# A change to a kernel

A Trainium2 kernel in raw Bass. Each change is traced through the code before it is run; then its result is given, and at the end why.

## The inputs

The reference program's inputs, by name, type and shape:

~~~text
x: float32 [3125, 256]
src: int32 [50000]
dst: int32 [50000]
edge_type_2: int32 [50000]
edge_weight: float32 [50000]
L0_gnn_W_src: float32 [256, 256]
L0_gnn_W_dst: float32 [256, 256]
L0_gnn_att_src: float32 [2, 8, 32]
L0_gnn_att_dst: float32 [2, 8, 32]
L0_gnn_bias: float32 [256]
L0_gnn_ln1_g: float32 [256]
L0_gnn_ln1_b: float32 [256]
L0_gnn_ln2_g: float32 [256]
L0_gnn_ln2_b: float32 [256]
L0_gnn_ffn_W1: float32 [1024, 256]
L0_gnn_ffn_b1: float32 [1024]
L0_gnn_ffn_W2: float32 [256, 1024]
L0_gnn_ffn_b2: float32 [256]
L0_ffn_gate_w: float32 [256, 16]
L0_ffn_gate_b: float32 [16]
L0_ffn_w1: float32 [16, 256, 512]
L0_ffn_b1: float32 [16, 512]
L0_ffn_w2: float32 [16, 512, 256]
L0_ffn_b2: float32 [16, 256]
L0_ffn_gamma: float32 [256]
L0_ffn_beta: float32 [256]
~~~

## The kernel

This version passes the check below. Parts that the changes do not touch are left out, as marked.

~~~python
import concourse.bass as bass
from concourse import mybir
from contextlib import ExitStack
P = 128
N_NODES = 3125
BLOCKS = -(-N_NODES // P)
ROWS = BLOCKS * P
N_EDGES = 50000
EDGE_TILES = -(-N_EDGES // P)
D = 256
KD = D // P
H, C = 8, 32
# ... lines 13 to 15 left out
EXPERTS, FE = 16, 512
KE = FE // P
EPS = 1e-5
LOT = 8
LOTS = 4
STEP = LOTS * LOT
CHUNKS = P // H
PER_CHUNK = -(-(EDGE_TILES + BLOCKS) // CHUNKS)
SLOTS = CHUNKS * PER_CHUNK
STEPS = SLOTS // STEP
SLOT_GROUPS = -(-SLOTS // P)
SCAN = PER_CHUNK * P
# ... lines 28 to 34 stand in the diff
bf16 = mybir.dt.bfloat16
u32 = mybir.dt.uint32
i32 = mybir.dt.int32
ALU = mybir.AluOpType
ACT = mybir.ActivationFunctionType
AX = mybir.AxisListType.X
def take(eng, sem, n=1):
    eng.wait_ge(sem, n)
    eng.sem_inc(sem, -n)
class Chain:
    def __init__(self, eng, sem):
        self.eng, self.sem, self.n = eng, sem, 0
    def __call__(self, ins):
        ins.then_inc(self.sem, 1)
        self.n += 1
        self.eng.wait_ge(self.sem, self.n)
    def also(self, ins):
        ins.then_inc(self.sem, 1)
        self.n += 1
    def close(self):
        self.eng.wait_ge(self.sem, self.n)
        self.eng.sem_inc(self.sem, -self.n)
        self.n = 0
def numbers(nc, eng, row, most):
    _, got = nc.values_load_multi_w_load_instructions(
        row, engines=[eng.engine], min_val=0, max_val=most,
        skip_runtime_bounds_check_because="the numbers are clamped on the chip when they are made")
    return got
def build(nc, a, out, scratch, stages=9):
    ctx = ExitStack()
    with ctx:
        def sem(name):
            return ctx.enter_context(nc.semaphore(name))
        def sb(name, shape, dt=fp32):
            return ctx.enter_context(nc.sbuf_tensor(name, shape, dt))
        banks = [ctx.enter_context(nc.psum_tensor(f"bank{i}", [P, 512], fp32)) for i in range(8)]
        ident = sb("ident", [P, P])
        ones = sb("ones", [P, P])
        before = sb("before", [P, P])
        lane = sb("lane", [P, P])
        part = sb("part", [P, 1])
        heads = sb("heads", [P, KD, H])
        arena = sb("arena", [P, 44000])
        def at(off, *dims, dt=fp32):
            n = 1
            for d in dims:
                n *= d
            assert off + n <= 44000, (off, n)
            v = arena[:, off:off + n]
            if dt != fp32:
                v = v.bitcast(dt)
            if len(dims) == 2:
                v = v.rearrange("p (a b) -> p a b", b=dims[1])
            elif len(dims) == 3:
                v = v.rearrange("p (a b c) -> p a b c", b=dims[1], c=dims[2])
            return v
# ... lines 91 to 93 left out
        dve_step = sem("dve_step")
# ... lines 95 to 97 left out
        PW = D + 4 * H
# ... lines 99 to 106 left out
        stats = at(o, BLOCKS, 6); o += BLOCKS * 6
        mean = at(o, BLOCKS); o += BLOCKS
        rstd = at(o, BLOCKS); o += BLOCKS
        tmp1 = at(o, BLOCKS); o += BLOCKS
# ... lines 111 to 130 left out
        def stats_to_scales(v, link, st, mn, rs, t, n_out):
            link(v.tensor_tensor(mn, st[:, :, 1], st[:, :, 4], ALU.add))
            link(v.tensor_tensor(t, st[:, :, 1], st[:, :, 4], ALU.subtract))
            link(v.tensor_scalar(mn, mn, 0.5, None, ALU.mult))
            link(v.tensor_tensor(t, t, t, ALU.mult))
            link(v.tensor_tensor(rs, st[:, :, 2], st[:, :, 5], ALU.add))
            link(v.tensor_scalar(rs, rs, 1.0 / D, EPS, ALU.mult, ALU.add))
            return v.scalar_tensor_tensor(out=rs, in0=t, scalar=0.25, in1=rs, op0=ALU.mult, op1=ALU.add)
        with nc.Block() as block:
            @block.sync
            def _(sp):
# ... lines 142 to 147 left out
                sp.dma_start(scratch["xs"].rearrange("(t p) d -> p t d", p=P), xs).then_inc(s_store, 16)
                sp.dma_start(scratch["xln"].rearrange("(t p) d -> p t d", p=P), xb).then_inc(s_store, 16)
                sp.dma_start(scratch["s"].rearrange("(t p) d -> p t d", p=P), sd[:, :, 0:2 * H]).then_inc(s_store, 16)
                sp.wait_ge(s_store, 48)
            @block.gpsimd
            def _(g):
# ... lines 154 to 162 left out
                link.also(g.affine_select(out=ident[:, :], in_=ident[:, :], compare_op=ALU.not_equal, fill=1.0,
                                          base=0, pattern=[[-1, P]], channel_multiplier=1))
                link.also(g.affine_select(out=before[:, :], in_=before[:, :], compare_op=ALU.is_gt, fill=0.0,
                                          base=0, pattern=[[1, P]], channel_multiplier=-1))
                link(g.affine_select(out=heads[:, :, :], in_=heads[:, :, :], compare_op=ALU.is_ge, fill=0.0,
                                     base=0, pattern=[[P, KD], [-C, H]], channel_multiplier=1))
                link(g.affine_select(out=heads[:, :, :], in_=heads[:, :, :], compare_op=ALU.is_ge, fill=0.0,
                                     base=C - 1, pattern=[[-P, KD], [C, H]], channel_multiplier=-1))
                link.close()
                g.sem_inc(s_const, 1)
            @block.vector
            def _(v):
# ... lines 175 to 181 left out
                v.sem_inc(s_attm, 1)
# ... lines 183 to 185 left out
                v.wait_ge(dve_step, link.n)
                stats_to_scales(v, link, stats, mean, rstd, tmp1, 1).then_inc(s_var, 1)
                v.wait_ge(s_v, 1)
                v.tensor_copy(wv[:, :, D:], banks[7][:, 0:KD * 4 * H].rearrange("p (k n) -> p k n", k=KD)).then_inc(s_vc, 1)
# ... lines 190 to 192 left out
                v.sem_inc(s_xlfree, GROUP)
                with v.Fori(0, BLOCKS // GROUP) as g:
                    for j in range(GROUP):
                        b = bass.ds(g * GROUP + j, 1)
                        take(v, s_xlfree)
                        v.tensor_scalar(xl[:, j, :], xb[:, b, :], mean[:, b], rstd[:, b],
                                        ALU.subtract, ALU.mult).then_inc(s_xl, 1)
# ... lines 200 to 208 left out
                v.sem_inc(s_tab, 1)
            @block.scalar
            def _(s):
                s.wait_ge(s_var, 1)
                s.activation(rstd, rstd, ACT.Sqrt).then_inc(s_std, 1)
                def turned_copy(j):
                    take(s, s_tr)
                    s.activation(xt[:, j, :, :], turn_slot(j), ACT.Copy).then_inc(s_xt, 1)
                def projected_copy(g, j):
                    take(s, s_pj)
                    s.activation(proj[:, bass.ds(g * GROUP + j, 1), :], banks[3 + j][:, 0:PW], ACT.Copy).then_inc(s_pjfree, 1)
# ... lines 220 to 226 left out
                s.sem_inc(s_projd, 1)
            @block.tensor
            def _(pe):
                pe.wait_ge(s_attm, 1)
                for m in range(KD):
                    for w, (wt, c0) in enumerate(((wsrc, 0), (wdst, T))):
                        for k in range(KD):
                            last = pe.matmul(banks[7][:, m * 4 * H + w * 2 * H: m * 4 * H + (w + 1) * 2 * H],
# ... lines 235 to 239 left out
                def turn(j):
                    take(pe, s_xl)
                    for k in range(KD):
                        last = pe.transpose(turn_slot(j)[:, k, :], xl[:, j, k * P:(k + 1) * P], ident[:, :])
                    last.then_inc(s_tr, 1)
                def project(j):
# ... lines 246 to 248 left out
                    for k in range(KD):
                        last = pe.matmul(banks[3 + j][:, 0:PW], xt[:, j, k, :], wv[:, k, :], start=(k == 0), stop=(k == KD - 1))
# ... lines 251 to 442 left out
                def turned_copy(h):
                    for q in range(2):
                        take(s, s_hott)
                        s.activation(hotT[:, h % 2, q * 512:(q + 1) * 512], banks[2 * (h % 2) + q][:, :], ACT.Copy).then_inc(s_hotc, 1)
# ... lines 447 to 455 left out
                def turn(h):
                    take(pe, s_hot)
                    for q in range(2):
                        for j in range(4):
                            last = pe.transpose(banks[2 * (h % 2) + q][:, j * P:(j + 1) * P],
                                                hot[:, h % 2, (4 * q + j) * P:(4 * q + j + 1) * P], ident[:, :])
                        last.then_inc(s_hott, 1)
# ... lines 463 to 505 left out
        with nc.Block() as block:
# ... lines 507 to 587 left out
            def _(pe):
                with pe.Fori(0, PER_CHUNK // 2) as i:
                    for u in range(2):
                        take(pe, s_pack)
                        for w in range(2):
                            last = pe.transpose(banks[u][:, w * P:(w + 1) * P], pack[:, u, w, :], ident[:, :])
# ... lines 594 to 617 left out
        with nc.Block() as block:
# ... lines 619 to 641 left out
            def _(v):
# ... lines 643 to 647 left out
                def weigh(i, h):
# ... lines 649 to 652 left out
                    rows = xg[:, h * LOT:(h + 1) * LOT, 0:D].rearrange("p s (h c) -> p s h c", c=C)
# ... lines 654 to 659 left out
                def add(h, blocks):
                    for j in range(LOT):
# ... lines 662 to 667 left out
                        if j % HB == HB - 1:
                            v.wait_ge(dve_step, link.n)
                            v.sem_inc(s_partfree, 1)
# ... lines 671 to 696 left out
        x1 = at(2 * BLOCKS * D, BLOCKS, D)
        x0 = at(3 * BLOCKS * D, BLOCKS, D)
        o = 4 * BLOCKS * D
        stats = at(o, BLOCKS, 6); o += BLOCKS * 6
        mean = at(o, BLOCKS); o += BLOCKS
        rstd = at(o, BLOCKS); o += BLOCKS
        tmp1 = at(o, BLOCKS); o += BLOCKS
# ... lines 704 to 734 left out
        def spread(vec):
            return vec.unsqueeze(1).to_broadcast([P, BLOCKS, D])
        def all_stats(v, link, rows):
            for b in range(BLOCKS):
                link.also(v.bn_stats(stats[:, b, :], rows[:, b, :]))
            v.wait_ge(dve_step, link.n)
            return stats_to_scales(v, link, stats, mean, rstd, tmp1, 1)
        half = GT // 2
        with nc.Block() as block:
            @block.sync
            def _(sp):
                sp.dma_start(h1, scratch["xs"].rearrange("(t p) d -> p t d", p=P)).then_inc(s_nin, 16)
                sp.dma_start(xln, scratch["xln"].rearrange("(t p) d -> p t d", p=P)).then_inc(s_nin, 16)
# ... lines 748 to 751 left out
                sp.dma_start(scratch["x1"].rearrange("(t p) d -> p t d", p=P), x1).then_inc(s_x1st, 16)
                sp.wait_ge(s_xn, 1)
                sp.dma_start(scratch["xn"].rearrange("(t p) d -> p t d", p=P), h1).then_inc(s_x1st, 16)
                sp.wait_ge(s_x1st, 32)
            @block.scalar
            def _(s):
                for n in range(6):
                    s.dma_start(vecs[:, n, :], a["vecs"][n:n + 1, :].to_broadcast([P, D])).then_inc(s_fw, 16)
                s.dma_start(fb1, a["ffn_b1"]).then_inc(s_fw, 16)
                s.wait_ge(s_var1, 1)
                s.activation(rstd, rstd, ACT.Sqrt).then_inc(s_std1, 1)
                s.wait_ge(s_fw, 16 * 9)
                with s.Fori(0, BLOCKS // GROUP) as i:
                    for q in range(3):
                        take(s, s_ft)
                        n = min(4, KD * GROUP - 4 * q)
                        s.activation(fturn[:, 4 * q:4 * q + n, :], banks[q][:, 0:n * P].rearrange("p (n e) -> p n e", e=P),
                                     ACT.Copy).then_inc(s_ftc, 1)
                    for f in range(KF):
                        for u in range(2):
                            take(s, s_up)
                            s.activation(fmid[:, f, u * half:(u + 1) * half], banks[3 + u][:, 0:half], ACT.Gelu,
                                         bias=fb1[:, f:f + 1]).then_inc(s_gelu, 1)
                s.wait_ge(s_var2, 1)
                s.activation(rstd, rstd, ACT.Sqrt).then_inc(s_std2, 1)
                s.wait_ge(s_var3, 1)
                s.activation(rstd, rstd, ACT.Sqrt).then_inc(s_std3, 1)
            @block.vector
            def _(v):
# ... lines 781 to 803 left out
                v.sem_inc(s_downfree, 2)
                with v.Fori(0, BLOCKS // GROUP) as i:
# ... lines 806 to 808 left out
                    v.wait_ge(dve_step, link.n)
                    link(v.tensor_tensor(hs, hs, vecs[:, 1, :].unsqueeze(1).to_broadcast([P, GROUP, D]), ALU.mult))
                    link(v.tensor_tensor(hs, hs, vecs[:, 2, :].unsqueeze(1).to_broadcast([P, GROUP, D]), ALU.add))
                    v.sem_inc(s_hs, 1)
                    for j in range(GROUP):
                        take(v, s_down)
                        link(v.tensor_tensor(x1[:, bass.ds(i * GROUP + j, 1), :], banks[5 + j % 2][:, 0:D], hs[:, j, :], ALU.add))
                        v.sem_inc(s_downfree, 1)
                    link.close()
                link(v.tensor_tensor(x1, x1, spread(vecs[:, 5, :]), ALU.add))
                all_stats(v, link, x1).then_inc(s_var2, 1)
                v.wait_ge(s_std2, 1)
                link(v.reciprocal(rstd, rstd))
                for b in range(BLOCKS):
                    link.also(v.tensor_scalar(x1[:, b, :], x1[:, b, :], mean[:, b:b + 1], rstd[:, b:b + 1], ALU.subtract, ALU.mult))
                v.wait_ge(dve_step, link.n)
                link(v.tensor_tensor(x1, x1, spread(vecs[:, 3, :]), ALU.mult))
                link(v.tensor_tensor(x1, x1, spread(vecs[:, 4, :]), ALU.add))
                link(v.tensor_tensor(x1, x1, x0, ALU.add))
                v.sem_inc(s_x1, 1)
                all_stats(v, link, x1).then_inc(s_var3, 1)
                v.wait_ge(s_std3, 1)
                link(v.reciprocal(rstd, rstd))
                for b in range(BLOCKS):
                    link.also(v.tensor_scalar(h1[:, b, :], x1[:, b, :], mean[:, b:b + 1], rstd[:, b:b + 1], ALU.subtract, ALU.mult))
                link.close()
                v.sem_inc(s_xn, 1)
            @block.tensor
            def _(pe):
                pe.wait_ge(s_fw, 16 * 9)
                with pe.Fori(0, BLOCKS // GROUP) as i:
                    take(pe, s_hs)
                    for n in range(KD * GROUP):
                        k, j = divmod(n, GROUP)
                        last = pe.transpose(banks[n // 4][:, n % 4 * P:(n % 4 + 1) * P], hs[:, j, k * P:(k + 1) * P], ident[:, :])
                        if n % 4 == 3 or n == KD * GROUP - 1:
                            last.then_inc(s_ft, 1)
                    take(pe, s_ftc, 3)
                    turned_in = fturn.rearrange("p (k j) e -> p k (j e)", k=KD)
                    for f in range(KF):
                        for u in range(2):
                            if f >= 1:
                                take(pe, s_gelu)
                            for k in range(KD):
                                last = pe.matmul(banks[3 + u][:, 0:half], fw1[:, k, f * P:(f + 1) * P],
                                                 turned_in[:, k, u * half:(u + 1) * half], start=(k == 0), stop=(k == KD - 1))
                            last.then_inc(s_up, 1)
                    take(pe, s_gelu, 2)
                    for j in range(GROUP):
                        take(pe, s_downfree)
                        for f in range(KF):
                            last = pe.matmul(banks[5 + j % 2][:, 0:D], fmid[:, f, j * P:(j + 1) * P], fw2[:, f, :],
                                             start=(f == 0), stop=(f == KF - 1))
                        last.then_inc(s_down, 1)
        if stages == 6:
            return
        xn = at(0, BLOCKS, D)
# ... lines 866 to 899 stand in the diff
        s_e2 = sem("second_difference_ready")
        s_e2x = sem("second_exponential_ready")
        s_chosen = sem("choices_ready")
# ... lines 903 to 923 stand in the diff
                g.wait_ge(s_scat, 16 * ASSIGN)
# ... lines 925 to 937 stand in the diff
                for b in range(BLOCKS):
                    link.also(v.max_index(topi[:, b, :], top[:, b, :], logits[:, b, :]))
                link(v.tensor_tensor(mixw[:, 1, :], top[:, :, 1], top[:, :, 0], ALU.subtract))
                v.sem_inc(s_e2, 1)
                link.also(v.tensor_copy(topf[:, 0, :], topi[:, :, 0]))
                link(v.tensor_copy(topf[:, 1, :], topi[:, :, 1]))
# ... lines 944 to 962 stand in the diff
                link(v.tensor_copy(ntile, ntile_i))
# ... lines 964 to 1003 stand in the diff
                    part_of = chosen[:, u * hw:(u + 1) * hw, :].rearrange("p j e -> p (j e)")
                    pe.matmul(banks[2 + u][:, 0:hw * EXPERTS], before[:, :], part_of, start=True, stop=True)
                    last = pe.matmul(banks[4 + u][:, 0:hw * EXPERTS], ones[:, :], part_of, start=True, stop=True)
# ... lines 1007 to 1026 stand in the diff
        s_eh = sem("expert_hidden_ready")
        s_er = sem("expert_hidden_clipped")
# ... lines 1029 to 1108 stand in the diff
                        last.then_inc(s_ey, 1)
        if stages == 8:
            return
        ya = at(0, BLOCKS, D)
# ... lines 1113 to 1174 stand in the diff
    import concourse.bacc as bacc
    from concourse import mybir
    from concourse.bass_utils import run_bass_kernel_spmd as run
    g = {k: np.asarray(v) for k, v in inputs.items()}
    tiles = lambda v, fill: np.pad(v, (0, EDGE_TILES * P - N_EDGES), constant_values=fill).reshape(EDGE_TILES, P)
    arrays = {
        "x": np.pad(g["x"], ((0, ROWS - N_NODES), (0, 0))),
        "W_srcT": g["L0_gnn_W_src"].T, "W_src": g["L0_gnn_W_src"], "W_dst": g["L0_gnn_W_dst"],
        "att": np.concatenate([g["L0_gnn_att_src"].reshape(T, D), g["L0_gnn_att_dst"].reshape(T, D)]).T,
        "src": tiles(g["src"], 0), "dst": tiles(g["dst"], 4095),
        "kind": tiles(g["edge_type_2"], 0), "weight": tiles(g["edge_weight"], 0),
    }
    arrays.update({
# ... lines 1188 to 1194 stand in the diff
    nc = bacc.Bacc("TRN2", target_bir_lowering=False, num_devices=1)
    a = {k: nc.dram_tensor("in_" + k, v.shape, mybir.dt.from_np(v.dtype), kind="ExternalInput").ap() for k, v in arrays.items()}
    f32 = mybir.dt.float32
# ... lines 1198 to 1204 stand in the diff
    return r.results[0]["out"]
~~~

## The check

Each version is built for the chip and then run in the instruction-level simulator with its race detector on. The run must end, and the outputs must be finite and agree with the reference within bounds. A version can fail by a data race, a semaphore race, a deadlock, NaN or inf, wrong values, a read of memory that it has not written, or a refusal by the build. The simulator fills memory that was never written with NaN and refuses most reads of bytes that still belong to an earlier tile.

## Change 1, to the kernel above

~~~diff
--- before.py
+++ after.py
@@ -28,7 +28,11 @@
 NEG = -3.0e38
 SUMS = D + 2 * H + 1
 ASSIGN = 2 * BLOCKS
-TILES = (2 * ROWS + EXPERTS * (P - 1)) // P
+TURN = 6
+TILES = -(-((2 * ROWS + EXPERTS * (P - 1)) // P) // TURN) * TURN
+TILES_AHEAD = TILES + 2
+PARTS = 3
+QUAD = 32
 GROUP = 5
 GT = GROUP * P
 fp32 = mybir.dt.float32
@@ -866,34 +870,38 @@
         o = BLOCKS * D
         gw = at(o, KD, EXPERTS); o += KD * EXPERTS
         gb = at(o, EXPERTS); o += EXPERTS
-        gx = at(o, 2, D); o += 2 * D
-        gt = at(o, 2, KD, P); o += 2 * KD * P
+        cmp = at(o, TILES_AHEAD, EXPERTS); o += TILES_AHEAD * EXPERTS
         logits = at(o, BLOCKS, EXPERTS); o += BLOCKS * EXPERTS
         top = at(o, BLOCKS, 8); o += BLOCKS * 8
         topi = at(o, BLOCKS, 8, dt=u32); o += BLOCKS * 8
         topf = at(o, 2, BLOCKS); o += 2 * BLOCKS
         chosen = at(o, ASSIGN, EXPERTS); o += ASSIGN * EXPERTS
-        rank = at(o, ASSIGN, EXPERTS); o += ASSIGN * EXPERTS
-        total = at(o, ASSIGN, EXPERTS); o += ASSIGN * EXPERTS
         upto = at(o, ASSIGN, EXPERTS); o += ASSIGN * EXPERTS
         ntile = at(o, EXPERTS); o += EXPERTS
         ntile_i = at(o, EXPERTS, dt=i32); o += EXPERTS
         cum = at(o, EXPERTS); o += EXPERTS
         base = at(o, EXPERTS); o += EXPERTS
-        tileno = at(o, TILES); o += TILES
-        cmp = at(o, TILES, EXPERTS); o += TILES * EXPERTS
-        tile_exp = at(o, TILES); o += TILES
+        tileno = at(o, TILES_AHEAD); o += TILES_AHEAD
+        tile_exp = at(o, TILES_AHEAD); o += TILES_AHEAD
         posf = at(o, ASSIGN); o += ASSIGN
-        zeros = at(o, GROUP, D); o += GROUP * D
+        zeros = at(o, D); o += D
+        inpart = at(o, 1); o += 1
+        gxr = at(BLOCKS * D + KD * EXPERTS + EXPERTS, GROUP, D)
+        gtr = at(BLOCKS * D + KD * EXPERTS + EXPERTS + GROUP * D, GROUP, KD, P)
+        ew_at = 44000 - EXPERTS * (KD * FE + KE * D)
+        assert o <= ew_at
+        ew1 = at(ew_at, EXPERTS, KD * FE)
+        ew2 = at(ew_at + EXPERTS * KD * FE, EXPERTS, KE * D)
         mixw = sb("mixw", [P, 2, BLOCKS])
         pos = sb("pos", [P, ASSIGN], u32)
-        texp = sb("texp", [P, TILES], i32)
-        pick = sb("pick", [EXPERTS, TILES])
+        texp = sb("texp", [P, TILES_AHEAD], i32)
+        pick = sb("pick", [PARTS * QUAD, TILES_AHEAD], bf16)
         s_gw = sem("gate_weights_loaded")
         s_zero = sem("zeros_made")
         s_zst = sem("expert_rows_cleared")
         s_tile = sem("tile_numbers_ready")
         s_gx = sem("gate_block_ready")
+        s_gxfree = sem("gate_block_used")
         s_gt = sem("gate_block_turned")
         s_gtc = sem("gate_turned_copied")
         s_lg = sem("logits_ready")
@@ -903,21 +911,30 @@
         s_ranks = sem("ranks_ready")
         s_pos = sem("rows_assigned")
         s_scat = sem("rows_scattered")
+        s_ew = sem("expert_weights_loaded")
+        s_gates = sem("gate_steps_done")
+        CLEAR = 4
+        def gate_turn(j):
+            return banks[5 + j % 3][:, 0:D].rearrange("p (k n) -> p k n", k=KD)
         with nc.Block() as block:
             @block.sync
             def _(sp):
                 sp.dma_start(gw, a["gate_w"].rearrange("(k p) n -> p k n", p=P)).then_inc(s_gw, 16)
                 sp.dma_start(gb, a["gate_b"].to_broadcast([P, EXPERTS])).then_inc(s_gw, 16)
                 sp.wait_ge(s_zero, 1)
-                for n in range(TILES // GROUP):
-                    sp.dma_start(scratch["xe"][n * GT:(n + 1) * GT, :].rearrange("(t p) d -> p t d", p=P), zeros).then_inc(s_zst, 16)
+                for n in range(TILES_AHEAD // CLEAR):
+                    sp.dma_start(scratch["xe"][n * CLEAR * P:(n + 1) * CLEAR * P, :].rearrange("(t p) d -> p t d", p=P),
+                                 zeros.unsqueeze(1).to_broadcast([P, CLEAR, D])).then_inc(s_zst, 16)
+                for e in range(EXPERTS):
+                    sp.dma_start(ew1[:, e, :].rearrange("p (k f) -> p k f", k=KD), a["ew1"][e].rearrange("(k p) f -> p k f", p=P)).then_inc(s_ew, 16)
+                    sp.dma_start(ew2[:, e, :].rearrange("p (k f) -> p k f", k=KE), a["ew2"][e].rearrange("(k p) f -> p k f", p=P)).then_inc(s_ew, 16)
             @block.gpsimd
             def _(g):
                 g.memset(zeros, 0.0).then_inc(s_zero, 1)
-                g.iota(tileno, pattern=[[1, TILES]], base=0, channel_multiplier=0,
+                g.iota(tileno, pattern=[[1, TILES_AHEAD]], base=0, channel_multiplier=0,
                        allow_small_or_imprecise_dtypes=True).then_inc(s_tile, 1)
+                g.wait_ge(s_zst, 16 * (TILES_AHEAD // CLEAR))
                 g.wait_ge(s_pos, 1)
-                g.wait_ge(s_zst, 16 * (TILES // GROUP))
                 for j in range(ASSIGN):
                     g.indirect_dma_start(out=scratch["xe"], out_offset=bass.IndirectOffsetOnAxis(ap=pos[:, j:j + 1], axis=0),
                                          in_=xn[:, j % BLOCKS, :], in_offset=None).then_inc(s_scat, 16)
@@ -925,13 +942,15 @@
             @block.vector
             def _(v):
                 link = Chain(v, dve_step)
+                v.sem_inc(s_gxfree, GROUP)
                 v.wait_ge(s_gw, 32)
-                with v.Fori(0, BLOCKS) as i:
-                    b = bass.ds(i, 1)
-                    v.tensor_copy(gx[:, 0, :], xn[:, b, :]).then_inc(s_gx, 1)
-                    take(v, s_lg)
-                    link(v.tensor_tensor(logits[:, b, :], banks[1][:, 0:EXPERTS], gb, ALU.add))
-                    link.close()
+                with v.Fori(0, BLOCKS // GROUP) as i:
+                    for j in range(GROUP):
+                        take(v, s_gxfree)
+                        v.tensor_copy(gxr[:, j, :], xn[:, bass.ds(i * GROUP + j, 1), :]).then_inc(s_gx, 1)
+                v.wait_ge(s_lg, 1)
+                link(v.tensor_tensor(logits, banks[1][:, 0:BLOCKS * EXPERTS].rearrange("p (b e) -> p b e", e=EXPERTS),
+                                     gb.unsqueeze(1).to_broadcast([P, BLOCKS, EXPERTS]), ALU.add))
                 for b in range(BLOCKS):
                     link.also(v.max(top[:, b, :], logits[:, b, :]))
                 v.wait_ge(dve_step, link.n)
@@ -944,19 +963,21 @@
                 link(v.tensor_tensor(chosen, lane[:, 0:EXPERTS].unsqueeze(1).to_broadcast([P, ASSIGN, EXPERTS]),
                                      topf.rearrange("p k b -> p (k b)").unsqueeze(2).to_broadcast([P, ASSIGN, EXPERTS]), ALU.is_equal))
                 v.sem_inc(s_chosen, 1)
+                link(v.memset(cmp, 1.0))
                 v.wait_ge(s_e2x, 1)
                 link(v.tensor_scalar(mixw[:, 0, :], mixw[:, 1, :], 1.0, None, ALU.add))
                 link(v.reciprocal(mixw[:, 0, :], mixw[:, 0, :]))
-                link(v.tensor_tensor(mixw[:, 1, :], mixw[:, 1, :], mixw[:, 0, :], ALU.mult))
+                link.also(v.tensor_tensor(mixw[:, 1, :], mixw[:, 1, :], mixw[:, 0, :], ALU.mult))
                 v.wait_ge(s_ranks, 1)
                 hw = ASSIGN // 2
-                for u in range(2):
-                    link.also(v.tensor_copy(rank[:, u * hw:(u + 1) * hw, :], banks[2 + u][:, 0:hw * EXPERTS].rearrange("p (j e) -> p j e", e=EXPERTS)))
-                    link.also(v.tensor_copy(total[:, u * hw:(u + 1) * hw, :], banks[4 + u][:, 0:hw * EXPERTS].rearrange("p (j e) -> p j e", e=EXPERTS)))
-                link.also(v.memset(cmp, 1.0))
+                def in_psum(n, u):
+                    return banks[n + u][:, 0:hw * EXPERTS].rearrange("p (j e) -> p j e", e=EXPERTS)
+                for e in range(EXPERTS):
+                    link.also(v.tensor_tensor_scan(upto[:, 0:hw, e], cmp[:, 0:hw, 0], in_psum(4, 0)[:, :, e], 0.0, ALU.mult, ALU.add))
                 v.wait_ge(dve_step, link.n)
                 for e in range(EXPERTS):
-                    link.also(v.tensor_tensor_scan(upto[:, :, e], cmp[:, 0:ASSIGN, 0], total[:, :, e], 0.0, ALU.mult, ALU.add))
+                    link.also(v.tensor_tensor_scan(upto[:, hw:, e], cmp[:, 0:hw, 0], in_psum(4, 1)[:, :, e],
+                                                   upto[:, hw - 1, e:e + 1], ALU.mult, ALU.add))
                 v.wait_ge(dve_step, link.n)
                 link(v.tensor_scalar(ntile_i, upto[:, ASSIGN - 1, :], float(P - 1), None, ALU.add))
                 link(v.tensor_single_scalar(ntile_i, ntile_i, 7, ALU.arith_shift_right))
@@ -964,40 +985,59 @@
                 link(v.tensor_tensor_scan(cum, cmp[:, 0, :], ntile, 0.0, ALU.mult, ALU.add))
                 link(v.tensor_tensor(base, cum, ntile, ALU.subtract))
                 link(v.tensor_scalar(base, base, float(P), None, ALU.mult))
-                link(v.tensor_tensor(upto, upto, total, ALU.subtract))
-                link(v.tensor_tensor(rank, rank, upto, ALU.add))
-                link(v.tensor_tensor(rank, rank, base.unsqueeze(1).to_broadcast([P, ASSIGN, EXPERTS]), ALU.add))
-                link(v.tensor_tensor(rank, rank, chosen, ALU.mult))
-                link(v.tensor_reduce(posf, rank, AX, ALU.add))
+                for n, op in ((4, ALU.subtract), (2, ALU.add)):
+                    for u in range(2):
+                        cols = upto[:, u * hw:(u + 1) * hw, :]
+                        link(v.tensor_tensor(cols, cols, in_psum(n, u), op))
+                link(v.tensor_tensor(upto, upto, base.unsqueeze(1).to_broadcast([P, ASSIGN, EXPERTS]), ALU.add))
+                link(v.tensor_tensor(upto, upto, chosen, ALU.mult))
+                link(v.tensor_reduce(posf, upto, AX, ALU.add))
                 link(v.tensor_copy(pos[:, :], posf))
                 v.sem_inc(s_pos, 1)
                 v.wait_ge(s_tile, 1)
-                link(v.tensor_tensor(cmp, cum.unsqueeze(1).to_broadcast([P, TILES, EXPERTS]),
-                                     tileno.unsqueeze(2).to_broadcast([P, TILES, EXPERTS]), ALU.is_le))
+                link(v.tensor_tensor(cmp, cum.unsqueeze(1).to_broadcast([P, TILES_AHEAD, EXPERTS]),
+                                     tileno.unsqueeze(2).to_broadcast([P, TILES_AHEAD, EXPERTS]), ALU.is_le))
                 link(v.tensor_reduce(tile_exp, cmp, AX, ALU.add))
                 link(v.tensor_scalar(tile_exp, tile_exp, float(EXPERTS - 1), None, ALU.min))
                 link.also(v.tensor_copy(texp[:, :], tile_exp))
-                link(v.tensor_scalar(pick[:, :], tile_exp[0:EXPERTS], part[0:EXPERTS, :], None, ALU.is_equal))
+                link(v.tensor_copy(inpart, part[:, :]))
+                for n in range(1, PARTS):
+                    rows = inpart[n * QUAD:(n + 1) * QUAD]
+                    link.also(v.tensor_scalar(rows, rows, -float(n * QUAD), None, ALU.add))
+                v.wait_ge(dve_step, link.n)
+                link(v.tensor_scalar(pick[:, :], tile_exp[0:PARTS * QUAD], inpart[0:PARTS * QUAD], None, ALU.is_equal))
                 link.close()
             @block.scalar
             def _(s):
-                with s.Fori(0, BLOCKS) as i:
-                    take(s, s_gt)
-                    s.activation(gt[:, 0, :, :], banks[0][:, 0:D].rearrange("p (k n) -> p k n", k=KD), ACT.Copy).then_inc(s_gtc, 1)
+                with s.Fori(0, BLOCKS // GROUP) as i:
+                    for j in range(GROUP):
+                        take(s, s_gt)
+                        s.activation(gtr[:, j, :, :], gate_turn(j), ACT.Copy).then_inc(s_gtc, 1)
                 s.wait_ge(s_e2, 1)
                 s.activation(mixw[:, 1, :], mixw[:, 1, :], ACT.Exp).then_inc(s_e2x, 1)
             @block.tensor
             def _(pe):
                 pe.wait_ge(s_gw, 32)
-                with pe.Fori(0, BLOCKS) as i:
+                def turn(j):
                     take(pe, s_gx)
                     for k in range(KD):
-                        last = pe.transpose(banks[0][:, k * P:(k + 1) * P], gx[:, 0, k * P:(k + 1) * P], ident[:, :])
+                        last = pe.transpose(gate_turn(j)[:, k, :], gxr[:, j, k * P:(k + 1) * P], ident[:, :])
                     last.then_inc(s_gt, 1)
+                def gate(i, j):
                     take(pe, s_gtc)
+                    pe.sem_inc(s_gxfree, 1)
                     for k in range(KD):
-                        last = pe.matmul(banks[1][:, 0:EXPERTS], gt[:, 0, k, :], gw[:, k, :], start=(k == 0), stop=(k == KD - 1))
-                    last.then_inc(s_lg, 1)
+                        last = pe.matmul(banks[1][:, bass.ds((i * GROUP + j) * EXPERTS, EXPERTS)], gtr[:, j, k, :], gw[:, k, :],
+                                         start=(k == 0), stop=(k == KD - 1))
+                    return last
+                with pe.Fori(0, BLOCKS // GROUP) as i:
+                    turn(0)
+                    for j in range(1, GROUP):
+                        turn(j)
+                        gate(i, j - 1)
+                    gate(i, GROUP - 1).then_inc(s_gates, 1)
+                pe.wait_ge(s_gates, BLOCKS // GROUP)
+                pe.sem_inc(s_lg, 1)
                 pe.wait_ge(s_chosen, 1)
                 hw = ASSIGN // 2
                 for u in range(2):
@@ -1007,20 +1047,24 @@
                 last.then_inc(s_ranks, 1)
         if stages == 7:
             return
+        NB = FE + D
         o = 0
-        ew1 = at(o, EXPERTS, KD * FE); o += EXPERTS * KD * FE
-        ew2 = at(o, EXPERTS, KE * D); o += EXPERTS * KE * D
-        ein = at(o, GROUP, D); o += GROUP * D
+        ein = at(o, TURN, D); o += TURN * D
         eturn = at(o, 2, KD, P); o += 2 * KD * P
         ehid = at(o, 2, FE); o += 2 * FE
         ehturn = at(o, 2, KE, P); o += 2 * KE * P
-        eout = at(o, GROUP, D); o += GROUP * D
-        epick = at(o, 2, P)[0:EXPERTS]; o += 2 * P
-        eb1 = at(o, FE)[0:EXPERTS]; o += FE
-        eb2 = at(o, D)[0:EXPERTS]; o += D
-        s_ew = sem("expert_weights_loaded")
-        s_ein = [sem(f"expert_tile_loaded{j}") for j in range(GROUP)]
-        s_einfree = [sem(f"expert_tile_used{j}") for j in range(GROUP)]
+        eout = at(o, TURN, D); o += TURN * D
+        biases = at(o, NB)[0:PARTS * QUAD]; o += NB
+        left = at(o, NB)[0:PARTS * QUAD]; o += NB
+        bpart = at(o, NB // 2, dt=bf16)[0:PARTS * QUAD]; o += NB // 2
+        bparts = at(o, NB // 2, dt=bf16)[0:PARTS * QUAD]; o += NB // 2
+        epick = at(o, P, dt=bf16)[0:PARTS * QUAD].rearrange("p (u n) -> p u n", u=2); o += P
+        assert o <= ew_at
+        s_bclear = sem("bias_rows_cleared")
+        s_bias = sem("biases_loaded")
+        s_bparts = sem("bias_parts_ready")
+        s_ein = [sem(f"expert_tile_loaded{j}") for j in range(TURN)]
+        s_einfree = [sem(f"expert_tile_used{j}") for j in range(TURN)]
         s_epick = sem("expert_picked")
         s_et = sem("expert_tile_turned")
         s_etc = sem("expert_turned_copied")
@@ -1029,80 +1073,112 @@
         s_eht = sem("expert_hidden_turned")
         s_ehc = sem("expert_hidden_copied")
         s_ey = sem("expert_product_ready")
-        s_eyc = [sem(f"expert_output_ready{j}") for j in range(GROUP)]
-        s_eys = [sem(f"expert_output_stored{j}") for j in range(GROUP)]
-        s_eofree = [sem(f"expert_output_free{j}") for j in range(GROUP)]
-        EX = TILES // GROUP
+        s_eyc = [sem(f"expert_output_ready{j}") for j in range(TURN)]
+        s_eys = [sem(f"expert_output_stored{j}") for j in range(TURN)]
+        s_eofree = [sem(f"expert_output_free{j}") for j in range(TURN)]
+        TURNS = TILES // TURN
         xe_t = scratch["xe"].rearrange("(t p) d -> p t d", p=P)
         ye_t = scratch["ye"].rearrange("(t p) d -> p t d", p=P)
         with nc.Block() as block:
             @block.sync
             def _(sp):
-                sp.dma_start(eb1, a["eb1"]).then_inc(s_ew, 16)
-                sp.dma_start(eb2, a["eb2"]).then_inc(s_ew, 16)
-                for e in range(EXPERTS):
-                    sp.dma_start(ew1[:, e, :].rearrange("p (k f) -> p k f", k=KD), a["ew1"][e].rearrange("(k p) f -> p k f", p=P)).then_inc(s_ew, 16)
-                    sp.dma_start(ew2[:, e, :].rearrange("p (k f) -> p k f", k=KE), a["ew2"][e].rearrange("(k p) f -> p k f", p=P)).then_inc(s_ew, 16)
-                with sp.Fori(0, EX) as i:
-                    for j in range(GROUP):
-                        take(sp, s_einfree[j])
-                        sp.dma_start(ein[:, j, :], xe_t[:, bass.ds(i * GROUP + j, 1), :]).then_inc(s_ein[j], 16)
+                for j in range(2):
+                    sp.dma_start(ein[:, j, :], xe_t[:, j, :]).then_inc(s_ein[j], 16)
+                sp.wait_ge(s_bclear, 1)
+                for n in range(PARTS):
+                    sp.dma_start(biases[n * QUAD:n * QUAD + EXPERTS, :], a["ebias"]).then_inc(s_bias, 16)
+                with sp.Fori(0, TURNS) as i:
+                    for j in range(2, TURN + 2):
+                        take(sp, s_einfree[j % TURN])
+                        sp.dma_start(ein[:, j % TURN, :], xe_t[:, bass.ds(i * TURN + j, 1), :]).then_inc(s_ein[j % TURN], 16)
             @block.gpsimd
             def _(g):
-                with g.Fori(0, EX) as i:
-                    for j in range(GROUP):
+                with g.Fori(0, TURNS) as i:
+                    for j in range(TURN):
                         take(g, s_eyc[j])
-                        g.dma_start(ye_t[:, bass.ds(i * GROUP + j, 1), :], eout[:, j, :]).then_inc(s_eys[j], 16)
-                    for j in range(GROUP):
+                        g.dma_start(ye_t[:, bass.ds(i * TURN + j, 1), :], eout[:, j, :]).then_inc(s_eys[j], 16)
+                    for j in range(TURN):
                         g.wait_ge(s_eys[j], 16 * (i + 1))
                         g.sem_inc(s_eofree[j], 1)
             @block.vector
             def _(v):
-                for j in range(GROUP):
+                for j in range(TURN):
+                    v.sem_inc(s_eofree[j], 1)
+                for j in range(2, TURN):
                     v.sem_inc(s_einfree[j], 1)
-                    v.sem_inc(s_eofree[j], 1)
-                with v.Fori(0, EX) as i:
-                    for j in range(GROUP):
-                        v.tensor_copy(epick[:, j % 2, :], pick[:, bass.ds(i * GROUP + j, 1)].to_broadcast([EXPERTS, P])).then_inc(s_epick, 1)
+                v.memset(biases, 0.0).then_inc(s_bclear, 1)
+                v.wait_ge(s_bias, 16 * PARTS)
+                link = Chain(v, dve_step)
+                link(v.tensor_copy(bpart, biases))
+                link.also(v.tensor_copy(bparts[0:QUAD], bpart[0:QUAD]))
+                link(v.tensor_tensor(left, biases, bpart, ALU.subtract))
+                link(v.tensor_copy(bpart, left))
+                link.also(v.tensor_copy(bparts[QUAD:2 * QUAD], bpart[QUAD:2 * QUAD]))
+                link(v.tensor_tensor(left, left, bpart, ALU.subtract))
+                link(v.tensor_copy(bparts[2 * QUAD:], left[2 * QUAD:]))
+                link.close()
+                v.sem_inc(s_bparts, 1)
+                def picked(i, j):
+                    v.tensor_copy(epick[:, j % 2, :], pick[:, bass.ds(i * TURN + j, 1)].to_broadcast([PARTS * QUAD, P])).then_inc(s_epick, 1)
+                picked(0, 0)
+                with v.Fori(0, TURNS) as i:
+                    for j in range(TURN):
+                        picked(i, j + 1)
                         take(v, s_eht)
                         v.tensor_copy(ehturn[:, j % 2, :, :].rearrange("p k n -> p (k n)"), banks[4 + j % 2][:, :]).then_inc(s_ehc, 1)
+                        take(v, s_eofree[j])
                         take(v, s_ey)
-                        take(v, s_eofree[j])
-                        v.sem_inc(s_einfree[j], 1)
                         v.tensor_copy(eout[:, j, :], banks[6 + j % 2][:, 0:D]).then_inc(s_eyc[j], 1)
             @block.scalar
             def _(s):
-                with s.Fori(0, EX) as i:
-                    for j in range(GROUP):
-                        take(s, s_et)
-                        s.activation(eturn[:, j % 2, :, :].rearrange("p k n -> p (k n)"), banks[j % 2][:, 0:D], ACT.Copy).then_inc(s_etc, 1)
-                        take(s, s_eh)
-                        s.activation(ehid[:, j % 2, :], banks[2 + j % 2][:, :], ACT.Relu).then_inc(s_er, 1)
+                def turned_copy(j):
+                    take(s, s_et)
+                    s.activation(eturn[:, j % 2, :, :].rearrange("p k n -> p (k n)"), banks[j % 2][:, 0:D], ACT.Copy).then_inc(s_etc, 1)
+                def clip(j):
+                    take(s, s_eh)
+                    s.activation(ehid[:, j % 2, :], banks[2 + j % 2][:, :], ACT.Relu).then_inc(s_er, 1)
+                turned_copy(0)
+                turned_copy(1)
+                clip(0)
+                with s.Fori(0, TURNS) as i:
+                    for j in range(TURN):
+                        turned_copy(j)
+                        clip(j + 1)
             @block.tensor
             def _(pe):
-                pe.wait_ge(s_ew, 16 * (2 + 2 * EXPERTS))
-                with pe.Fori(0, EX) as i:
-                    for j in range(GROUP):
-                        pe.wait_ge(s_ein[j], 16 * (i + 1))
-                        for k in range(KD):
-                            last = pe.transpose(banks[j % 2][:, k * P:(k + 1) * P], ein[:, j, k * P:(k + 1) * P], ident[:, :])
-                        last.then_inc(s_et, 1)
-                        e, = numbers(nc, pe, texp[0:1, bass.ds(i * GROUP + j, 1)], EXPERTS - 1)
-                        take(pe, s_epick)
-                        take(pe, s_etc)
-                        hid = banks[2 + j % 2][:, :]
-                        pe.matmul(hid, epick[:, j % 2, :], eb1, start=True, stop=False)
-                        for k in range(KD):
-                            last = pe.matmul(hid, eturn[:, j % 2, k, :], ew1[:, bass.ds(e, 1), k * FE:(k + 1) * FE],
-                                             start=False, stop=(k == KD - 1))
-                        last.then_inc(s_eh, 1)
+                def turn_in(loads, j):
+                    pe.wait_ge(s_ein[j % TURN], 16 * loads)
+                    for k in range(KD):
+                        last = pe.transpose(banks[j % 2][:, k * P:(k + 1) * P], ein[:, j % TURN, k * P:(k + 1) * P], ident[:, :])
+                    last.then_inc(s_et, 1)
+                def first_product(i, j):
+                    e, = numbers(nc, pe, texp[0:1, bass.ds(i * TURN + j, 1)], EXPERTS - 1)
+                    take(pe, s_epick)
+                    take(pe, s_etc)
+                    pe.sem_inc(s_einfree[j % TURN], 1)
+                    hid = banks[2 + j % 2][:, :]
+                    pe.matmul(hid, epick[:, j % 2, :], bparts[:, 0:FE], start=True, stop=False)
+                    for k in range(KD):
+                        last = pe.matmul(hid, eturn[:, j % 2, k, :], ew1[:, bass.ds(e, 1), k * FE:(k + 1) * FE],
+                                         start=False, stop=(k == KD - 1))
+                    last.then_inc(s_eh, 1)
+                pe.wait_ge(s_ew, 16 * 2 * EXPERTS)
+                pe.wait_ge(s_bparts, 1)
+                turn_in(1, 0)
+                turn_in(1, 1)
+                first_product(0, 0)
+                with pe.Fori(0, TURNS) as i:
+                    for j in range(TURN):
                         take(pe, s_er)
                         for k in range(KE):
                             last = pe.transpose(banks[4 + j % 2][:, k * P:(k + 1) * P], ehid[:, j % 2, k * P:(k + 1) * P], ident[:, :])
                         last.then_inc(s_eht, 1)
+                        turn_in(i + 1 + (j + 2) // TURN, j + 2)
+                        first_product(i, j + 1)
+                        e, = numbers(nc, pe, texp[0:1, bass.ds(i * TURN + j, 1)], EXPERTS - 1)
+                        prod = banks[6 + j % 2][:, 0:D]
+                        pe.matmul(prod, epick[:, j % 2, :], bparts[:, FE:NB], start=True, stop=False)
                         take(pe, s_ehc)
-                        prod = banks[6 + j % 2][:, 0:D]
-                        pe.matmul(prod, epick[:, j % 2, :], eb2, start=True, stop=False)
                         for k in range(KE):
                             last = pe.matmul(prod, ehturn[:, j % 2, k, :], ew2[:, bass.ds(e, 1), k * D:(k + 1) * D],
                                              start=False, stop=(k == KE - 1))
@@ -1113,62 +1189,86 @@
         yb = at(BLOCKS * D, BLOCKS, D)
         x1 = at(2 * BLOCKS * D, BLOCKS, D)
         xn = at(3 * BLOCKS * D, BLOCKS, D)
-        o = 4 * BLOCKS * D
+        yn = at(4 * BLOCKS * D, BLOCKS, D)
+        o = 5 * BLOCKS * D
         stats = at(o, BLOCKS, 6); o += BLOCKS * 6
         mean = at(o, BLOCKS); o += BLOCKS
         rstd = at(o, BLOCKS); o += BLOCKS
         tmp1 = at(o, BLOCKS); o += BLOCKS
         evec = at(o, 2, D); o += 2 * D
         s_c9 = sem("combine_inputs_loaded")
-        s_y = sem("expert_rows_gathered")
+        s_y = [sem(f"expert_rows_gathered{g}") for g in range(BLOCKS // GROUP)]
         s_var9 = sem("ln4_variances_ready")
         s_std9 = sem("ln4_deviations_ready")
+        s_sh9 = sem("ln4_shifts_ready")
+        s_nr9 = sem("ln4_normalised")
         s_fin = sem("result_ready")
         s_out = sem("result_stored")
         whole = N_NODES // P
         with nc.Block() as block:
             @block.sync
             def _(sp):
+                sp.dma_start(xn, scratch["xn"].rearrange("(t p) d -> p t d", p=P)).then_inc(s_c9, 16)
                 sp.dma_start(x1, scratch["x1"].rearrange("(t p) d -> p t d", p=P)).then_inc(s_c9, 16)
-                sp.dma_start(xn, scratch["xn"].rearrange("(t p) d -> p t d", p=P)).then_inc(s_c9, 16)
                 for n in range(2):
                     sp.dma_start(evec[:, n, :], a["evecs"][n:n + 1, :].to_broadcast([P, D])).then_inc(s_c9, 16)
-                sp.wait_ge(s_fin, 1)
-                sp.dma_start(out[0:whole * P, :].rearrange("(t p) d -> p t d", p=P), ya[:, 0:whole, :]).then_inc(s_out, 16)
-                sp.dma_start(out[whole * P:, :], ya[0:N_NODES - whole * P, whole, :]).then_inc(s_out, 16)
-                sp.wait_ge(s_out, 32)
+                for g in range(BLOCKS // GROUP):
+                    first, last = g * GROUP, min((g + 1) * GROUP, whole)
+                    sp.wait_ge(s_fin, g + 1)
+                    sp.dma_start(out[first * P:last * P, :].rearrange("(t p) d -> p t d", p=P), yn[:, first:last, :]).then_inc(s_out, 16)
+                sp.dma_start(out[whole * P:, :], yn[0:N_NODES - whole * P, whole, :]).then_inc(s_out, 16)
+                sp.wait_ge(s_out, 16 * (BLOCKS // GROUP + 1))
             @block.gpsimd
             def _(g):
-                for j in range(ASSIGN):
-                    g.indirect_dma_start(out=(ya, yb)[j // BLOCKS][:, j % BLOCKS, :], out_offset=None, in_=scratch["ye"],
-                                         in_offset=bass.IndirectOffsetOnAxis(ap=pos[:, j:j + 1], axis=0)).then_inc(s_y, 16)
+                for b in range(BLOCKS):
+                    for n, rows in enumerate((ya, yb)):
+                        g.indirect_dma_start(out=rows[:, b, :], out_offset=None, in_=scratch["ye"],
+                                             in_offset=bass.IndirectOffsetOnAxis(ap=pos[:, n * BLOCKS + b:n * BLOCKS + b + 1], axis=0)
+                                             ).then_inc(s_y[b // GROUP], 16)
             @block.vector
             def _(v):
                 link = Chain(v, dve_step)
                 v.wait_ge(s_c9, 64)
-                v.wait_ge(s_y, 16 * ASSIGN)
-                link.also(v.tensor_tensor(ya, ya, mixw[:, 0, :].unsqueeze(2).to_broadcast([P, BLOCKS, D]), ALU.mult))
-                link(v.tensor_tensor(yb, yb, mixw[:, 1, :].unsqueeze(2).to_broadcast([P, BLOCKS, D]), ALU.mult))
-                link(v.tensor_tensor(ya, ya, yb, ALU.add))
-                link(v.tensor_tensor(ya, ya, xn, ALU.add))
-                for b in range(BLOCKS):
-                    link.also(v.bn_stats(stats[:, b, :], ya[:, b, :]))
-                v.wait_ge(dve_step, link.n)
-                stats_to_scales(v, link, stats, mean, rstd, tmp1, 1).then_inc(s_var9, 1)
-                v.wait_ge(s_std9, 1)
-                link(v.reciprocal(rstd, rstd))
-                for b in range(BLOCKS):
-                    link.also(v.tensor_scalar(ya[:, b, :], ya[:, b, :], mean[:, b:b + 1], rstd[:, b:b + 1], ALU.subtract, ALU.mult))
-                v.wait_ge(dve_step, link.n)
-                link(v.tensor_tensor(ya, ya, spread(evec[:, 0, :]), ALU.mult))
-                link(v.tensor_tensor(ya, ya, spread(evec[:, 1, :]), ALU.add))
-                link(v.tensor_tensor(ya, ya, x1, ALU.add))
-                link.close()
-                v.sem_inc(s_fin, 1)
+                link(v.tensor_tensor(x1, x1, spread(evec[:, 1, :]), ALU.add))
+                def finish(g):
+                    rows = slice(g * GROUP, (g + 1) * GROUP)
+                    v.wait_ge(s_nr9, GROUP * (g + 1))
+                    link(v.tensor_tensor(yn[:, rows, :], yn[:, rows, :], evec[:, 0, :].unsqueeze(1).to_broadcast([P, GROUP, D]), ALU.mult))
+                    link(v.tensor_tensor(yn[:, rows, :], yn[:, rows, :], x1[:, rows, :], ALU.add))
+                    v.sem_inc(s_fin, 1)
+                for g in range(BLOCKS // GROUP):
+                    rows = slice(g * GROUP, (g + 1) * GROUP)
+                    v.wait_ge(s_y[g], 16 * 2 * GROUP)
+                    for b in range(g * GROUP, (g + 1) * GROUP):
+                        link.also(v.scalar_tensor_tensor(out=ya[:, b, :], in0=ya[:, b, :], scalar=mixw[:, 0, b:b + 1], in1=xn[:, b, :],
+                                                         op0=ALU.mult, op1=ALU.add))
+                    for n, b in enumerate(range(g * GROUP, (g + 1) * GROUP)):
+                        v.wait_ge(dve_step, link.n - GROUP + 1)
+                        link.also(v.scalar_tensor_tensor(out=ya[:, b, :], in0=yb[:, b, :], scalar=mixw[:, 1, b:b + 1], in1=ya[:, b, :],
+                                                         op0=ALU.mult, op1=ALU.add))
+                    for n, b in enumerate(range(g * GROUP, (g + 1) * GROUP)):
+                        v.wait_ge(dve_step, link.n - GROUP + 1)
+                        link.also(v.bn_stats(stats[:, b, :], ya[:, b, :]))
+                    v.wait_ge(dve_step, link.n)
+                    stats_to_scales(v, link, stats[:, rows, :], mean[:, rows], rstd[:, rows], tmp1[:, rows], 1).then_inc(s_var9, 1)
+                    if g:
+                        finish(g - 1)
+                    v.wait_ge(s_std9, g + 1)
+                    link(v.reciprocal(rstd[:, rows], rstd[:, rows]))
+                    link(v.scalar_tensor_tensor(out=mean[:, rows], in0=mean[:, rows], scalar=-1.0, in1=rstd[:, rows],
+                                                op0=ALU.mult, op1=ALU.mult))
+                    v.sem_inc(s_sh9, 1)
+                finish(BLOCKS // GROUP - 1)
+                link.close()
             @block.scalar
             def _(s):
-                s.wait_ge(s_var9, 1)
-                s.activation(rstd, rstd, ACT.Sqrt).then_inc(s_std9, 1)
+                for g in range(BLOCKS // GROUP):
+                    rows = slice(g * GROUP, (g + 1) * GROUP)
+                    s.wait_ge(s_var9, g + 1)
+                    s.activation(rstd[:, rows], rstd[:, rows], ACT.Sqrt).then_inc(s_std9, 1)
+                    s.wait_ge(s_sh9, g + 1)
+                    for b in range(g * GROUP, (g + 1) * GROUP):
+                        s.activation(yn[:, b, :], ya[:, b, :], ACT.Identity, bias=mean[:, b:b + 1], scale=rstd[:, b:b + 1]).then_inc(s_nr9, 1)
 _IN = ["x", "W_srcT", "W_src", "W_dst", "att", "src", "dst", "kind", "weight"]
 def kernel(**inputs):
     import numpy as np
@@ -1188,7 +1288,7 @@
         "vecs": np.stack([g["L0_gnn_" + k] for k in ("bias", "ln1_g", "ln1_b", "ln2_g", "ln2_b", "ffn_b2")]),
         "ffn_W1T": g["L0_gnn_ffn_W1"].T, "ffn_W2T": g["L0_gnn_ffn_W2"].T, "ffn_b1": g["L0_gnn_ffn_b1"].reshape(KF, P).T,
         "gate_w": g["L0_ffn_gate_w"], "gate_b": g["L0_ffn_gate_b"].reshape(1, EXPERTS),
-        "ew1": g["L0_ffn_w1"], "eb1": g["L0_ffn_b1"], "ew2": g["L0_ffn_w2"], "eb2": g["L0_ffn_b2"],
+        "ew1": g["L0_ffn_w1"], "ew2": g["L0_ffn_w2"], "ebias": np.concatenate([g["L0_ffn_b1"], g["L0_ffn_b2"]], 1),
         "evecs": np.stack([g["L0_ffn_gamma"], g["L0_ffn_beta"]]),
     })
     arrays = {k: np.ascontiguousarray(v) for k, v in arrays.items()}
@@ -1198,7 +1298,7 @@
     KIND = "Internal"
     scratch = {k: nc.dram_tensor(k + "_t", s, f32, kind=KIND).ap() for k, s in
                {"xs": (ROWS, D), "xln": (ROWS, D), "s": (ROWS, 2 * H), "ends": (P, 4), "ends2": (P, 2),
-                "x1": (ROWS, D), "xn": (ROWS, D), "xe": (TILES * P, D), "ye": (TILES * P, D)}.items()}
+                "x1": (ROWS, D), "xn": (ROWS, D), "xe": (TILES_AHEAD * P, D), "ye": (TILES * P, D)}.items()}
     out = nc.dram_tensor("out", (N_NODES, D), f32, kind="ExternalOutput").ap()
     build(nc, a, out, scratch, 9)
     r = run(nc, [{"in_" + k: v for k, v in arrays.items()}], core_ids=[0])
~~~

### Trace

1. The hunks in order.
- Constants: TILES goes 65 to 66 (TURN 6), with TILES_AHEAD 68, PARTS 3, QUAD 32.
- Stage 7 layout: `gxr`/`gtr` overlay `cmp`, `logits` and their neighbours; `ew1`/`ew2` move to the arena's top; `pick` becomes bf16 on 96 partitions.
- Stage 7 code: clearing by 4 tiles, early expert loads, a gate ring on banks 5-7 with results in bank 1, scans straight from PSUM.
- Stage 8: a software pipeline with slots `ein`/`eout` of 6, biases as three bf16 parts, free signals moved to PE.
- Stage 9: groups of five blocks, `yn`, `s_y` as a list, ACT normalises.
- Host: `ebias` replaces `eb1`/`eb2`; `xe` has 68 tiles.

2. Arena in stage 7, in fp32 words. `xn` ends at 6400, gw/gb at 6448, `cmp` (68x16) at 7536, `logits` 7936, `top` 8136, `topi` 8336, `topf` 8386, `chosen` 9186, `upto` 9986, four 16-word vectors 10050, `tileno` 10118, `tile_exp` 10186, `posf` 10236, `zeros` 10492, `inpart` 10493. `ew_at` is 44000 - 16*2048 = 11232, so the assert holds. `gxr` is 6448-7728 and `gtr` 7728-9008. They cover cmp, logits, top, topi, topf and part of chosen, but not tileno or zeros, which GPSIMD writes early.

3. Can `logits` be written over `gtr` while PE still reads it? The vector engine does `v.wait_ge(s_lg, 1)`. PE raises it only after `pe.wait_ge(s_gates, BLOCKS // GROUP)`, which counts completions of the last matmul of all five trips. The Trainium skill's TensorE page says matmuls complete in program order, so every gate read is complete, and so are the transposes and ACT copies feeding them. That overlay is ordered.

4. Gate ring. PE runs turn0, turn1, gate0, turn2, gate1, turn3, gate2, turn4, gate3, gate4. turn3 reuses bank 5 after gate0 took ACT's copy token; turn4 reuses bank 6 after gate1. In the next trip turn0 follows gate3's take and turn1 follows gate4's. `s_gxfree` starts at 5, and gate(i,j) adds one after the copy of its transposes; the rewrite of `gxr[j]` needs token 5i+j+6, which is exactly that one. ACT rewrites `gtr[j]` after `s_gt` of a later transpose, behind gate(i,j) in PE order.

5. Bank 1 columns are `(i*5+j)*16`, last 384-400. Does `start=True` of one block hurt earlier ones? The PSUM page says first_mm clears bits of the whole bank, not data. Each group's two matmuls are consecutive, so the second finds its own bits set and earlier columns keep their finished sums.

6. Scans. `link(v.memset(cmp, 1.0))` completes first; `in_psum(4, 0)` is the only PSUM tensor input. The second half starts from `upto[:, hw - 1, e:e + 1]`, a [P,1] operand written before the wait between the loops. `ntile` reads `upto[:, 49, :]` before the subtraction. Then upto - total + rank + base, times chosen, equals the removed arithmetic. Each in-place step is linked.

7. Clearing: 68/4 = 17 DMAs, the source repeated (legal for a source), and GPSIMD waits 16*17 before scattering. Expert weights land at 11232 and up, which nothing else in this block touches; PE waits `16 * 2 * EXPERTS` = 512, matching 32 DMAs.

8. `pick`: `inpart` becomes part, part-32, part-64 by quadrant. Lanes 16-31 of each quadrant never match an expert at most 15. All 96 rows of `biases` are memset, and `s_bclear` precedes the loads. bparts holds high, middle and low bf16 pieces in quadrants 0, 1, 2; the sum picked by K=96 restores the bias closely. Every read of `bpart` and `left` follows a linked wait, including the `also` copies before `bpart` is overwritten.

9. Stage 8 space: ein 1536, eturn 2048, ehid 3072, ehturn 4096, eout 5632, biases 6400, left 7168, bpart 7552, bparts 7936, epick 8064, under 11232. The old `xn` there was scattered with a wait on s_scat.

10. Load counts. Slots 0 and 1 load once before the loop. Trip 0 takes einfree[2..5] from the vector start, then [0] from first_product(0,0) and [1] from first_product(0,1). PE's `turn_in(i + 1 + (j + 2) // TURN, j + 2)` asks for load i+1 in slots 2-5 and i+2 in slots 0-1, which is what SP has issued. Trip 10 loads tiles 62-67, within 68, and slots 66, 67 were cleared. texp and pick are read up to 66, within 68. ye ends at tile 65. Could PE's increment of einfree[2] mix with the start value? It follows load 2, which SP issued only after taking that start value.

11. Is there a cycle at the start? ACT wants turns 0 and 1, then hidden 0; PE gives turn 0, turn 1, first_product 0. PE loop j=0 takes er0, transposes, turns tile 2, computes hidden 1 (epick 1 came before v's take of eht0), then waits ehc0. ACT copies tile 2 and clips 1. In a middle trip the order is identical. At the end one clip token and one free token remain, which nobody awaits. No cycle appears.

12. Reuse in stage 8. epick[(j+1)%2] is rewritten by `picked(i, j + 1)` after v took ey(j-1), so both bias matmuls of tile j-1 are complete. The riskier one: the second bias matmul into bank 6+j%2 now precedes `take(pe, s_ehc)`. Its reader was eout(j-2). PE already took ehc(j-1), whose copy follows eout(j-2) on the vector queue, which is strict FIFO; that copy's completion covers the earlier one. eturn[j%2] for tile j+2 follows clip j, hence first_product j. ehid and banks 4-5 are closed by the take of ehc of the earlier tile.

13. Stage 9. yn is at 25600-32000; the rest stays below 33000. Each s_y[g] gets 10 gathers, 160, as awaited. `link.n - GROUP + 1` at n=0 demands the first of five products, at n=1 the second, matching the block consumed. ACT's group g waits s_var9, then s_sh9 after the linked reciprocal and -mean*rstd. `finish(g - 1)` waits 5g normalisations, already enabled by the preceding s_sh9, so no cycle arises. Beta was folded into x1, giving the same sum. Stores cover tiles 0-23 plus 53 rows, six DMAs, 96.

14. Weighing: counts, overlays and shapes agree. The riskiest new access is the early bias matmul into banks 6-7, closed by `take(pe, s_ehc)` of the previous tile. The remaining doubt is builder acceptance of the register-held PSUM output and extra semaphores, which no printed line contradicts. The forecast is a pass.

Verdict before the run: it passes the check (chance of passing: 82 in 100).

### Result

The version passed the check.

## Why change 1 passed

A near version failed with a data race:

~~~text
RaceCondition: Single-core race (core 0)
WRITE(arena) without proper synchronization with prior op READ(arena) which is PE instruction #1893, but this WRITE is only synchronized with PE instructions through #1890.
Prior Instruction I-3834 :  PE Matmult out=[dt.float32@bank6_set:[[512, 128], [1, 128]]] in=[dt.float32@ident_set:[[128, 128], [1, 128]], dt.float32@arena_set+6448:[[44000, 128], [1, 128]]] start_tensor_calc=True stop_tensor_calc=True is_transpose=True tile_size=(128, 128) tile_position=(0, 0) 
[cut]
~~~

From that version to this one (the hunks that bear on the fault; 3 others are left out):

~~~diff
--- before.py
+++ after.py
@@ -887,6 +887,6 @@
         zeros = at(o, D); o += D
         inpart = at(o, 1); o += 1
-        gxr = at(BLOCKS * D + KD * EXPERTS + EXPERTS, 2, D)
-        gtr = at(BLOCKS * D + KD * EXPERTS + EXPERTS + 2 * D, 2, KD, P)
+        gxr = at(BLOCKS * D + KD * EXPERTS + EXPERTS, GROUP, D)
+        gtr = at(BLOCKS * D + KD * EXPERTS + EXPERTS + GROUP * D, GROUP, KD, P)
         ew_at = 44000 - EXPERTS * (KD * FE + KE * D)
         assert o <= ew_at
@@ -943,10 +943,10 @@
             def _(v):
                 link = Chain(v, dve_step)
-                v.sem_inc(s_gxfree, 2)
+                v.sem_inc(s_gxfree, GROUP)
                 v.wait_ge(s_gw, 32)
                 with v.Fori(0, BLOCKS // GROUP) as i:
                     for j in range(GROUP):
                         take(v, s_gxfree)
-                        v.tensor_copy(gxr[:, j % 2, :], xn[:, bass.ds(i * GROUP + j, 1), :]).then_inc(s_gx, 1)
+                        v.tensor_copy(gxr[:, j, :], xn[:, bass.ds(i * GROUP + j, 1), :]).then_inc(s_gx, 1)
                 v.wait_ge(s_lg, 1)
                 link(v.tensor_tensor(logits, banks[1][:, 0:BLOCKS * EXPERTS].rearrange("p (b e) -> p b e", e=EXPERTS),
@@ -1022,5 +1022,5 @@
                     take(pe, s_gx)
                     for k in range(KD):
-                        last = pe.transpose(gate_turn(j)[:, k, :], gxr[:, j % 2, k * P:(k + 1) * P], ident[:, :])
+                        last = pe.transpose(gate_turn(j)[:, k, :], gxr[:, j, k * P:(k + 1) * P], ident[:, :])
                     last.then_inc(s_gt, 1)
                 def gate(i, j):
~~~

The place most easily broken is reuse of `gxr`. Counting blocks 0 to 24, block n writes slot n mod 5 and needs token n+1. With `v.sem_inc(s_gxfree, GROUP)` giving five tokens, that token is the increment in `gate` of block n-5. That increment stands after `take(pe, s_gtc)`, so ACT has copied that block's transposes and the slot's last reads are complete.

The near version had two slots, `gxr[:, j % 2, :]`, and `v.sem_inc(s_gxfree, 2)`. Inside a trip this is sound: j=2 waits for the gate of j=0. But `GROUP` is 5, so j=4 and the next trip's j=0 both use slot 0. That j=0 copy needs only the increment in the gate of j=3, which waits for the copy of block 3 and stands behind `turn(4)` in program order only.

The message fits: a write to the arena unordered with PE transpose #1893, reading `arena_set+6448`, the start of slot 0, with synchronization reaching only #1890. The writing instruction is not named; it is likely that j=0 copy.

The deciding rule, that a slot's rewrite must wait for completion of its last read, rests on the message; the token counts come from the code.

On a chip. No chip run of this version is shown, and a pass in the simulator leaves that open.

The trace in hindsight. Step 4 decided it: token 5i+j+6 recounts as 5 initial plus 5i+j+1 gate increments, and the `s_gtc` take stands before that increment.

Step 11 is false at "one clip token and one free token remain". The clip token is right (67 made, 66 taken). But 5 `s_einfree` tokens remain (4 initial plus 67 from PE, less 66 taken), 6 `s_eofree` (6 plus 66, less 66), and one `s_etc` (68 less 67). Nothing waits for them.

Step 14 left open whether the builder accepts the register-held PSUM output and the extra semaphores; the result settles both for build and simulator.

To carry over. When a copy ring is indexed by j inside a loop of GROUP trips, check the slot sequence across the trip boundary: if the ring size does not divide GROUP, the free token may release a slot whose last reader is a later block.
